# Expert block loop: rounding of the gated activations moved from VectorE to ScalarE, with a doubled buffer and re-timed weight remainders

A Trainium2 kernel in raw Bass, reviewed for correctness before it was run.

## The reference

~~~python
import numpy as np
import jax
import jax.numpy as jnp
def _softmax(x, axis=-1):
    return jax.nn.softmax(x, axis=axis)
def _gelu(x):
    return jax.nn.gelu(x, approximate=True)
def _silu(x):
    return jax.nn.silu(x)
def _sigmoid(x):
    return jax.nn.sigmoid(x)
def _layernorm(x, axis=-1, eps=1e-05):
    m = jnp.mean(x, axis=axis, keepdims=True)
    v = jnp.var(x, axis=axis, keepdims=True)
    return (x - m) / jnp.sqrt(v + eps)
def _scatter_add(tgt, idx, src, axis=0):
    return tgt.at[idx].add(src)
def _segment_sum(src, seg, n):
    return jax.ops.segment_sum(src, seg, n)
kernel_name = 'mk_flamingo_gated_d2_seqx_r4_d9bf8c'
def setup_inputs(seed: int=0):
    np.random.seed(seed)
    _w = jnp.asarray
    def _rec_inputs():
        import jax
        import jax.numpy as jnp
        _rk = jax.random.key(seed)
        x = -0.0003929 + 0.9999 * jax.random.normal(jax.random.fold_in(_rk, 1), (8, 512, 256), jnp.float32)
        _lenS = 512 - jax.random.randint(jax.random.fold_in(_rk, 7), (8,), 0, max(1, 512 // 4) + 1, jnp.int32)
        _lenS2 = 512 - jax.random.randint(jax.random.fold_in(_rk, 8), (8,), 0, max(1, 512 // 4) + 1, jnp.int32)
        _ctx_1024P = jax.random.normal(jax.random.fold_in(_rk, 11), (8, 16, 256), jnp.float32)
        _ctx_1024c = jax.random.dirichlet(jax.random.fold_in(_rk, 511), 0.3 * jnp.ones((16,), jnp.float32), (8, 512))
        _ctx_1024t = jnp.einsum('bsk,bkd->bsd', _ctx_1024c, _ctx_1024P)
        _ctx_1024t = _ctx_1024t * jax.lax.rsqrt(jnp.mean(jnp.square(_ctx_1024t)) + 1e-12) * 0.953939
        ctx_1024 = 2.81802e-05 + 1.00001 * (_ctx_1024t + 0.3 * jax.random.normal(jax.random.fold_in(_rk, 611), (8, 512, 256), jnp.float32))
        _validS = jnp.arange(512)[None, :] < _lenS[:, None]
        _validS2 = jnp.arange(512)[None, :] < _lenS2[:, None]
        _causal = jnp.tril(jnp.ones((512, 512), dtype=bool))
        mask_BxSxS2_ik0 = jnp.where(jnp.broadcast_to(_validS2[:, None, :], (8, 512, 512)), 0, 1).astype(jnp.int32)
        _g = jax.random.normal(jax.random.fold_in(_rk, 9001), (2, 2), jnp.float32)
        _g = jnp.sign(_g) * jnp.maximum(jnp.abs(_g), 1.0) + (_g == 0) * 1.0
        g_xattn = _g[0]
        g_ffn = _g[1]
        return (x, ctx_1024, mask_BxSxS2_ik0, g_xattn, g_ffn)
    x, ctx_1024, mask_BxSxS2_ik0, g_xattn, g_ffn = _rec_inputs()
    def _L0_xattn_setup():
        import jax, jax.numpy as jnp
        import numpy as np
        D_MODEL = 256
        NUM_HEADS = 16
        HEAD_DIM = D_MODEL // NUM_HEADS
        key = jax.random.key(seed)
        ks = jax.random.split(key, 11)
        B, S = (4, 1024)
        scale = 1.0 / np.sqrt(D_MODEL)
        inp = {'q': jax.random.normal(ks[0], (B, S, D_MODEL), jnp.float32), 'k': jax.random.normal(ks[1], (B, S, D_MODEL), jnp.float32), 'v': jax.random.normal(ks[2], (B, S, D_MODEL), jnp.float32), 'Wq': jax.random.normal(ks[3], (D_MODEL, D_MODEL), jnp.float32) * scale, 'bq': jax.random.normal(ks[4], (D_MODEL,), jnp.float32) * scale, 'Wk': jax.random.normal(ks[5], (D_MODEL, D_MODEL), jnp.float32) * scale, 'bk': jax.random.normal(ks[6], (D_MODEL,), jnp.float32) * scale, 'Wv': jax.random.normal(ks[7], (D_MODEL, D_MODEL), jnp.float32) * scale, 'bv': jax.random.normal(ks[8], (D_MODEL,), jnp.float32) * scale, 'Wo': jax.random.normal(ks[9], (D_MODEL, D_MODEL), jnp.float32) * scale, 'bo': jax.random.normal(ks[10], (D_MODEL,), jnp.float32) * scale}
        return inp
    _L0_xattn_all = _L0_xattn_setup()
    _L0_xattn_in = {k: v for k, v in _L0_xattn_all.items() if k in ('Wq', 'bq', 'Wk', 'bk', 'Wv', 'bv', 'Wo', 'bo')}
    del _L0_xattn_all
    def _L0_ffn_setup():
        import jax, jax.numpy as jnp
        import numpy as np
        EXP_W, MAN_W = (4, 3)
        EXP_MAC, MAN_MAC = (5, 10)
        B, S, D = (8, 512, 256)
        H = 4 * D
        def float_quantize(x, exp, man):
            bias = 2 ** (exp - 1) - 1
            min_exp = 1 - bias
            max_val = (2.0 - 2.0 ** (-man)) * 2.0 ** bias
            ax = jnp.abs(x)
            e = jnp.floor(jnp.log2(jnp.where(ax > 0, ax, 1.0)))
            e = jnp.maximum(e, float(min_exp))
            scale = jnp.exp2(e - man)
            q = jnp.round(x / scale) * scale
            q = jnp.where(jnp.abs(q) > max_val, jnp.sign(x) * jnp.inf, q)
            return jnp.where(ax == 0, x, q)
        key = jax.random.key(seed)
        k = jax.random.split(key, 5)
        return {'x': jax.random.normal(k[0], (B, S, D), dtype=jnp.float32), 'w1': jax.random.normal(k[1], (H, D), dtype=jnp.float32) * 0.02, 'b1': jax.random.normal(k[2], (H,), dtype=jnp.float32) * 0.02, 'w2': jax.random.normal(k[3], (D, H), dtype=jnp.float32) * 0.02, 'b2': jax.random.normal(k[4], (D,), dtype=jnp.float32) * 0.02}
    _L0_ffn_all = _L0_ffn_setup()
    _L0_ffn_in = {k: v for k, v in _L0_ffn_all.items() if k in ('w1', 'b1', 'w2', 'b2')}
    del _L0_ffn_all
    def _L1_xattn_setup():
        import jax, jax.numpy as jnp
        import numpy as np
        D_MODEL = 256
        HEADS = 16
        D_K = D_MODEL // HEADS
        LN_EPS = 1e-06
        NEG_INF = -1000000000.0
        def _layernorm(x, scale, bias):
            mu = jnp.mean(x, axis=-1, keepdims=True)
            var = jnp.var(x, axis=-1, keepdims=True)
            return (x - mu) * jax.lax.rsqrt(var + LN_EPS) * scale + bias
        key = jax.random.key(seed)
        ks = jax.random.split(key, 8)
        bs, sq, skv = (4, 512, 512)
        init = 1.0 / np.sqrt(D_MODEL)
        return {'kv': jax.random.normal(ks[0], (bs, skv, D_MODEL), jnp.float32), 'q': jax.random.normal(ks[1], (bs, sq, D_MODEL), jnp.float32), 'mask': jax.random.randint(ks[2], (bs, sq, skv), 0, 2, jnp.int32), 'Wq': jax.random.normal(ks[3], (D_MODEL, D_MODEL), jnp.float32) * init, 'bq': jnp.zeros((D_MODEL,), jnp.float32), 'Wk': jax.random.normal(ks[4], (D_MODEL, D_MODEL), jnp.float32) * init, 'bk': jnp.zeros((D_MODEL,), jnp.float32), 'Wv': jax.random.normal(ks[5], (D_MODEL, D_MODEL), jnp.float32) * init, 'bv': jnp.zeros((D_MODEL,), jnp.float32), 'qn_scale': jnp.ones((D_MODEL,), jnp.float32), 'qn_bias': jnp.zeros((D_MODEL,), jnp.float32), 'kn_scale': jnp.ones((D_MODEL,), jnp.float32), 'kn_bias': jnp.zeros((D_MODEL,), jnp.float32), 'vn_scale': jnp.ones((D_MODEL,), jnp.float32), 'vn_bias': jnp.zeros((D_MODEL,), jnp.float32), 'Wo': jax.random.normal(ks[6], (D_MODEL, D_MODEL), jnp.float32) * init, 'bo': jnp.zeros((D_MODEL,), jnp.float32)}
    _L1_xattn_all = _L1_xattn_setup()
    _L1_xattn_in = {k: v for k, v in _L1_xattn_all.items() if k in ('Wq', 'bq', 'Wk', 'bk', 'Wv', 'bv', 'qn_scale', 'qn_bias', 'kn_scale', 'kn_bias', 'vn_scale', 'vn_bias', 'Wo', 'bo')}
    del _L1_xattn_all
    def _L1_ffn_setup():
        import jax, jax.numpy as jnp
        import numpy as np
        HIDDEN = 256
        FFN = 1024
        NUM_EXPERTS = 8
        TOP_K = 2
        BATCH, SEQ = (2, 512)
        key = jax.random.key(seed)
        ks = jax.random.split(key, 6)
        s_h = 1.0 / np.sqrt(HIDDEN)
        s_f = 1.0 / np.sqrt(FFN)
        return {'hidden_states': jax.random.normal(ks[0], (BATCH, SEQ, HIDDEN), jnp.float32), 'gate_w': jax.random.uniform(ks[1], (HIDDEN, NUM_EXPERTS), jnp.float32, -s_h, s_h), 'gate_b': jax.random.uniform(ks[2], (NUM_EXPERTS,), jnp.float32, -s_h, s_h), 'w1': jax.random.uniform(ks[3], (NUM_EXPERTS, HIDDEN, FFN), jnp.float32, -s_h, s_h), 'w3': jax.random.uniform(ks[4], (NUM_EXPERTS, HIDDEN, FFN), jnp.float32, -s_h, s_h), 'w2': jax.random.uniform(ks[5], (NUM_EXPERTS, FFN, HIDDEN), jnp.float32, -s_f, s_f)}
    _L1_ffn_all = _L1_ffn_setup()
    _L1_ffn_in = {k: v for k, v in _L1_ffn_all.items() if k in ('gate_w', 'gate_b', 'w1', 'w3', 'w2')}
    del _L1_ffn_all
    return {'x': x, 'ctx_1024': ctx_1024, 'mask_BxSxS2_ik0': mask_BxSxS2_ik0, 'g_xattn': g_xattn, 'g_ffn': g_ffn, 'L0_xattn_Wq': _L0_xattn_in['Wq'], 'L0_xattn_bq': _L0_xattn_in['bq'], 'L0_xattn_Wk': _L0_xattn_in['Wk'], 'L0_xattn_bk': _L0_xattn_in['bk'], 'L0_xattn_Wv': _L0_xattn_in['Wv'], 'L0_xattn_bv': _L0_xattn_in['bv'], 'L0_xattn_Wo': _L0_xattn_in['Wo'], 'L0_xattn_bo': _L0_xattn_in['bo'], 'L0_ffn_w1': _L0_ffn_in['w1'], 'L0_ffn_b1': _L0_ffn_in['b1'], 'L0_ffn_w2': _L0_ffn_in['w2'], 'L0_ffn_b2': _L0_ffn_in['b2'], 'L1_xattn_Wq': _L1_xattn_in['Wq'], 'L1_xattn_bq': _L1_xattn_in['bq'], 'L1_xattn_Wk': _L1_xattn_in['Wk'], 'L1_xattn_bk': _L1_xattn_in['bk'], 'L1_xattn_Wv': _L1_xattn_in['Wv'], 'L1_xattn_bv': _L1_xattn_in['bv'], 'L1_xattn_qn_scale': _L1_xattn_in['qn_scale'], 'L1_xattn_qn_bias': _L1_xattn_in['qn_bias'], 'L1_xattn_kn_scale': _L1_xattn_in['kn_scale'], 'L1_xattn_kn_bias': _L1_xattn_in['kn_bias'], 'L1_xattn_vn_scale': _L1_xattn_in['vn_scale'], 'L1_xattn_vn_bias': _L1_xattn_in['vn_bias'], 'L1_xattn_Wo': _L1_xattn_in['Wo'], 'L1_xattn_bo': _L1_xattn_in['bo'], 'L1_ffn_gate_w': _L1_ffn_in['gate_w'], 'L1_ffn_gate_b': _L1_ffn_in['gate_b'], 'L1_ffn_w1': _L1_ffn_in['w1'], 'L1_ffn_w3': _L1_ffn_in['w3'], 'L1_ffn_w2': _L1_ffn_in['w2']}
def reference(x, ctx_1024, mask_BxSxS2_ik0, g_xattn, g_ffn, L0_xattn_Wq, L0_xattn_bq, L0_xattn_Wk, L0_xattn_bk, L0_xattn_Wv, L0_xattn_bv, L0_xattn_Wo, L0_xattn_bo, L0_ffn_w1, L0_ffn_b1, L0_ffn_w2, L0_ffn_b2, L1_xattn_Wq, L1_xattn_bq, L1_xattn_Wk, L1_xattn_bk, L1_xattn_Wv, L1_xattn_bv, L1_xattn_qn_scale, L1_xattn_qn_bias, L1_xattn_kn_scale, L1_xattn_kn_bias, L1_xattn_vn_scale, L1_xattn_vn_bias, L1_xattn_Wo, L1_xattn_bo, L1_ffn_gate_w, L1_ffn_gate_b, L1_ffn_w1, L1_ffn_w3, L1_ffn_w2):
    import jax
    import jax.numpy as jnp
    def _L0_xattn_ref(q, k, v, Wq, bq, Wk, bk, Wv, bv, Wo, bo):
        import jax, jax.numpy as jnp
        import numpy as np
        D_MODEL = 256
        NUM_HEADS = 16
        HEAD_DIM = D_MODEL // NUM_HEADS
        b, s, _ = q.shape
        Q = (q @ Wq + bq).reshape(b, s, NUM_HEADS, HEAD_DIM)
        K = (k @ Wk + bk).reshape(b, s, NUM_HEADS, HEAD_DIM)
        V = (v @ Wv + bv).reshape(b, s, NUM_HEADS, HEAD_DIM)
        score = jnp.einsum('bsid,bsjd->bsij', Q, K) / np.sqrt(HEAD_DIM)
        w = jax.nn.softmax(score, axis=-1)
        attn = jnp.einsum('bsij,bsjd->bsid', w, V).reshape(b, s, D_MODEL)
        return attn @ Wo + bo
    def _L0_ffn_ref(x, w1, b1, w2, b2):
        import jax, jax.numpy as jnp
        import numpy as np
        EXP_W, MAN_W = (4, 3)
        EXP_MAC, MAN_MAC = (5, 10)
        B, S, D = (8, 512, 256)
        H = 4 * D
        def float_quantize(x, exp, man):
            bias = 2 ** (exp - 1) - 1
            min_exp = 1 - bias
            max_val = (2.0 - 2.0 ** (-man)) * 2.0 ** bias
            ax = jnp.abs(x)
            e = jnp.floor(jnp.log2(jnp.where(ax > 0, ax, 1.0)))
            e = jnp.maximum(e, float(min_exp))
            scale = jnp.exp2(e - man)
            q = jnp.round(x / scale) * scale
            q = jnp.where(jnp.abs(q) > max_val, jnp.sign(x) * jnp.inf, q)
            return jnp.where(ax == 0, x, q)
        h = jax.nn.relu(jnp.einsum('bsd,hd->bsh', x, w1) + b1)
        hq = float_quantize(h, EXP_W, MAN_W)
        wq = float_quantize(w2, EXP_W, MAN_W)
        bq = float_quantize(b2, EXP_MAC, MAN_MAC)
        out = jnp.einsum('bsh,dh->bsd', hq, wq) + bq
        out = float_quantize(out, EXP_MAC, MAN_MAC)
        return out
    def _L1_xattn_ref(kv, q, mask, Wq, bq, Wk, bk, Wv, bv, qn_scale, qn_bias, kn_scale, kn_bias, vn_scale, vn_bias, Wo, bo):
        import jax, jax.numpy as jnp
        import numpy as np
        D_MODEL = 256
        HEADS = 16
        D_K = D_MODEL // HEADS
        LN_EPS = 1e-06
        NEG_INF = -1000000000.0
        def _layernorm(x, scale, bias):
            mu = jnp.mean(x, axis=-1, keepdims=True)
            var = jnp.var(x, axis=-1, keepdims=True)
            return (x - mu) * jax.lax.rsqrt(var + LN_EPS) * scale + bias
        bs = q.shape[0]
        query = _layernorm(q @ Wq + bq, qn_scale, qn_bias)
        key = _layernorm(kv @ Wk + bk, kn_scale, kn_bias)
        value = _layernorm(kv @ Wv + bv, vn_scale, vn_bias)
        query = query.reshape(bs, -1, HEADS, D_K).transpose(0, 2, 1, 3)
        key = key.reshape(bs, -1, HEADS, D_K).transpose(0, 2, 1, 3)
        value = value.reshape(bs, -1, HEADS, D_K).transpose(0, 2, 1, 3)
        scores = jnp.einsum('bhqd,bhkd->bhqk', query, key) / jnp.sqrt(jnp.asarray(D_K, query.dtype))
        m = mask[:, None, :, :]
        scores = jnp.where(m == 0, NEG_INF, scores)
        probs = jax.nn.softmax(scores, axis=-1)
        out = jnp.einsum('bhqk,bhkd->bhqd', probs, value)
        out = out.transpose(0, 2, 1, 3).reshape(bs, -1, D_MODEL)
        return out @ Wo + bo
    def _L1_ffn_ref(hidden_states, gate_w, gate_b, w1, w3, w2):
        import jax, jax.numpy as jnp
        import numpy as np
        HIDDEN = 256
        FFN = 1024
        NUM_EXPERTS = 8
        TOP_K = 2
        BATCH, SEQ = (2, 512)
        B, S, D = hidden_states.shape
        T = B * S
        x = hidden_states.reshape(T, D)
        logits = x @ gate_w + gate_b
        probs = jax.nn.softmax(logits.astype(jnp.float32), axis=-1)
        top_w, top_idx = jax.lax.top_k(probs, TOP_K)
        top_w = top_w / jnp.sum(top_w, axis=-1, keepdims=True)
        combine = jnp.zeros((T, NUM_EXPERTS), jnp.float32)
        combine = combine.at[jnp.arange(T)[:, None], top_idx].set(top_w)
        combine = combine.astype(x.dtype)
        h = jax.nn.silu(jnp.einsum('td,edf->tef', x, w1)) * jnp.einsum('td,edf->tef', x, w3)
        out_e = jnp.einsum('tef,efd->ted', h, w2)
        out = jnp.einsum('ted,te->td', out_e, combine)
        return out.reshape(B, S, D)
    x = x + jnp.tanh(g_xattn[0]) * _L0_xattn_ref(_layernorm(x, axis=-1), ctx_1024, ctx_1024, L0_xattn_Wq, L0_xattn_bq, L0_xattn_Wk, L0_xattn_bk, L0_xattn_Wv, L0_xattn_bv, L0_xattn_Wo, L0_xattn_bo)
    x = x + jnp.tanh(g_ffn[0]) * _L0_ffn_ref(_layernorm(x, axis=-1), L0_ffn_w1, L0_ffn_b1, L0_ffn_w2, L0_ffn_b2)
    x = x + jnp.tanh(g_xattn[1]) * _L1_xattn_ref(ctx_1024, _layernorm(x, axis=-1), mask_BxSxS2_ik0, L1_xattn_Wq, L1_xattn_bq, L1_xattn_Wk, L1_xattn_bk, L1_xattn_Wv, L1_xattn_bv, L1_xattn_qn_scale, L1_xattn_qn_bias, L1_xattn_kn_scale, L1_xattn_kn_bias, L1_xattn_vn_scale, L1_xattn_vn_bias, L1_xattn_Wo, L1_xattn_bo)
    x = x + jnp.tanh(g_ffn[1]) * _L1_ffn_ref(_layernorm(x, axis=-1), L1_ffn_gate_w, L1_ffn_gate_b, L1_ffn_w1, L1_ffn_w3, L1_ffn_w2)
    return x
_drawn_inputs = setup_inputs
def setup_inputs(seed=0):
    import zlib
    import numpy as np
    out = dict(_drawn_inputs(seed))
    spreads = {'g_ffn': (-1.0, 0.6),
     'L1_xattn_bq': (0.0, 0.416),
     'L1_xattn_bk': (0.0, 0.8),
     'L1_xattn_bv': (0.0, 0.1),
     'L1_xattn_qn_scale': (1.0, 0.2),
     'L1_xattn_qn_bias': (0.0, 0.452),
     'L1_xattn_kn_scale': (1.0, 0.2),
     'L1_xattn_kn_bias': (0.0, 0.8),
     'L1_xattn_vn_scale': (1.0, 0.2),
     'L1_xattn_vn_bias': (0.0, 0.1),
     'L1_xattn_bo': (0.0, 0.1)}
    factors = {'L0_xattn_bq': 4.147,
     'L0_xattn_bk': 4.001,
     'L0_xattn_bv': 3.472,
     'L0_ffn_b1': 7.862,
     'L0_ffn_b2': 4.206,
     'L1_ffn_gate_b': 5.338}
    for name, (base, spread) in spreads.items():
        noise = np.random.default_rng([zlib.crc32(name.encode()), seed]).standard_normal(out[name].shape)
        drawn = base * np.exp(spread * noise) if base else spread * noise
        out[name] = jnp.asarray(drawn.astype(out[name].dtype))
    for name, factor in factors.items():
        out[name] = (out[name] * factor).astype(out[name].dtype)
    return out
~~~

## The kernel before

This version passed the check below.

Parts that the change does not touch are left out, as marked.

~~~python
import concourse.bass as bass
from concourse import mybir
from contextlib import ExitStack
from itertools import islice
F32, BF16, F16, F8 = mybir.dt.float32, mybir.dt.bfloat16, mybir.dt.float16, mybir.dt.float8e4
F32R = mybir.dt.float32r
I32, U32 = mybir.dt.int32, mybir.dt.uint32
ALU, ACT, AX = mybir.AluOpType, mybir.ActivationFunctionType, mybir.AxisListType
P = 128
BATCH, SEQ, D = 8, 512, 256
T = BATCH * SEQ
NT = T // P
TPB = SEQ // P
KC = D // P
H, DH = 16, D // 16
FF = 1024
FC = FF // P
NE, TOPK = 8, 2
BLK = 256
NBLK = T * TOPK // BLK + NE - 1
ROWS = NBLK * BLK
BT = BLK // P
WIDE = D + 2
PER_ZERO = 6
# ... lines 25 to 40 left out
QK_A, QK_B, FOLD = 6, 5, 4
QK_OWN = DH - QK_A - QK_B
PV_OWN = 7
PV_POOL = H - PV_OWN
PAIR = 2 * P
NPAIR = FC // 2
def first_layer(nc, x, ctxT, g_xattn, g_ffn, W, F0, X, tg, ident_f, stats, mu_rs, xs_dram):
    Wq, bq, Wk, bk, Wv, bv, Wo, bo = W
    w1T, b1, w2T, b2 = F0
    with ExitStack() as ctx:
        sb = lambda n, s, d=F32: ctx.enter_context(nc.sbuf_tensor("a_" + n, s, d))
        sem = lambda n: ctx.enter_context(nc.semaphore("a_" + n))
# ... lines 53 to 96 left out
        ps = ctx.enter_context(nc.psum_tensor("a_ps", [P, 8, 512], F32))
# ... lines 98 to 126 left out
        PARTS_OF_X = (range(0, TPB), range(TPB, NT // 2), range(NT // 2, NT))
        ROUNDS = range(-3, NT + 7)
# ... lines 129 to 174 left out
        def _(pool):
# ... lines 176 to 186 left out
            def x_deviations(n):
# ... lines 188 to 190 left out
                pool.wait_ge(rstd_done, n + 1)
                pool.tensor_tensor(shift[:, tiles], shift[:, tiles], mu_rs[:, 1, tiles], ALU.mult).then_inc(shift_done, 1)
            def f_deviations(b):
                pair = slice(2 * b, 2 * b + 2)
                pool.wait_ge(f_stats, b + 1)
                pool.tensor_tensor(mu_rs[:, 1, pair], eps_t[:, pair], half[:, pair], ALU.pow).then_inc(f_rstd, 1)
                pool.wait_ge(f_rstd, b + 1)
                pool.tensor_tensor(shift[:, pair], shift[:, pair], mu_rs[:, 1, pair], ALU.mult).then_inc(f_shift, 1)
            def scores(t, block):
                pool.wait_ge(q_copied, t + 1)
                wait(pool, s_ps, t)
                pool.tensor_tensor(slices(pool_qk[:, 0:QK_A * H * H], QK_A), queries(q_sb[t % 2][:, 0:QK_A * H], QK_A),
                                   keys(k_sb[t % 2][:, QK_OWN * H:(QK_OWN + QK_A) * H], QK_A), ALU.mult).then_inc(a_made, 1)
                pool.tensor_tensor(slices(pool_qk[:, QK_A * H * H:], QK_B), queries(q_sb[t % 2][:, QK_A * H:], QK_B),
                                   keys(k_sb[t % 2][:, (QK_OWN + QK_A) * H:], QK_B), ALU.mult).then_inc(b_made, 1)
                if block is not None:
                    f_deviations(block)
# ... lines 208 to 211 left out
            def weighted(t):
                pool.wait_ge(e_ready, t + 1)
                wait(pool, pv_read, t)
                pool.tensor_tensor(heads(pool_pv[:, :], PV_POOL), probabilities(e_[t % 2][:, PV_OWN * H:], PV_POOL),
                                   values(v_sb[t % 3][:, :], PV_POOL), ALU.mult).then_inc(pv_made, 1)
            x_deviations(0)
            x_deviations(1)
# ... lines 219 to 228 left out
        def _(pe):
# ... lines 230 to 269 left out
            def hidden(b, n):
                pe.wait_ge(x_low, b + 1)
                wait(pe, h_act, FC * b + 2 * n)
                for k in range(2):
                    f = 2 * n + k
# ... lines 275 to 279 left out
            def f_project(t):
                b, j = t // 2, t % 2
                pe.wait_ge(h_act, FC * (b + 1))
                pe.wait_ge(y_used, min(t + 6, NT))
                wait(pe, f_used, t)
# ... lines 285 to 320 left out
        def _(act):
# ... lines 322 to 331 left out
            def xT_copy(t):
                act.wait_ge(xT_ps, t + 1)
                act.activation(xnT[:, :, :].rearrange("p c n -> p (c n)"), ps_T, ACT.Copy).then_inc(xT_sb, 1)
            def kv_copy(t):
                act.wait_ge(kv_ps, t + 1)
# ... lines 337 to 340 left out
                wait(act, pv_made, t - 2)
                act.activation(v_sb[t % 3][:, :], ps_kv[:, D:2 * D], ACT.Copy).then_inc(kv_sb, 1)
            def q_copy(t):
                act.wait_ge(q_ps, t + 1)
                act.activation(q_sb[t % 2][:, :], ps_q[:, QK_OWN * H:], ACT.Copy).then_inc(q_copied, 1)
            def oT_copy(t):
                act.wait_ge(oT_ps, t + 1)
                act.activation(oT[:, :, :].rearrange("p c n -> p (c n)"), ps_T, ACT.Copy).then_inc(oT_sb, 1)
            def exp(t):
                act.wait_ge(s_ready, t + 1)
# ... lines 351 to 367 left out
            def f_result(t):
                act.wait_ge(fy_ps, t + 1)
                act.activation(oq[:, :], ps_y, ACT.Copy).then_inc(f_cast, 1)
                act.wait_ge(f_cast, t + 1)
                act.activation(ps_y, oq[:, :], ACT.Copy, scale=tg[:, 2:3]).then_inc(f_out, 1)
            def f_high(b):
                act.wait_ge(fx_ps, b + 1)
                act.activation(x_hi[:, :, :].rearrange("p c n -> p (c n)"), ps_x, ACT.Copy).then_inc(x_high, 1)
            def f_weights():
                act.wait_ge(f_in, 4 * 16)
                act.activation(w1_hi[:, :, :], w1[:, :, :], ACT.Copy).then_inc(w1_high, 1)
                act.activation(w2q[:, :, :].rearrange("p f n -> p (f n)"), w2[:, :, :].rearrange("p f n -> p (f n)"),
                               ACT.Copy, saturate=False)
                act.activation(b2q[:, :], b2_row[:, :], ACT.Copy).then_inc(w2_cast, 1)
            for t in ROUNDS:
                if within(t + 2):
# ... lines 384 to 407 left out
        def _(dve):
# ... lines 409 to 420 left out
            def split_biases():
# ... lines 422 to 428 left out
                steps.wait()
                dve.tensor_tensor(part(2), bias_rest[:, :], part(1), ALU.subtract).then_inc(bias_split, 1)
            def own_scores(t):
                dve.wait_ge(q_copied, t + 1)
# ... lines 433 to 438 left out
            def largest(t):
# ... lines 440 to 442 left out
                steps.wait()
                dve.tensor_tensor(sm[:, :].rearrange("p (i j) -> p i j", i=H), s3, wide(mx), ALU.subtract).then_inc(s_ready, 1)
            def own_values(t):
                dve.wait_ge(e_ps, t + 1)
# ... lines 447 to 453 left out
            def other_values(t):
# ... lines 455 to 459 left out
                dve.tensor_tensor(by_head(on[t % 2][:, :]), by_head(ps_o), rden[:, :].unsqueeze(2).broadcast_to([P, H, DH]),
                                  ALU.mult).then_inc(o_ready, 1)
                dve.wait_ge(o_ready, t + 1)
            def update(t):
                dve.wait_ge(y_ps, t + 1)
                dve.scalar_tensor_tensor(out=X[:, t, :], in0=ps_y, scalar=tg[:, 0:1], in1=X[:, t, :],
                                         op0=ALU.mult, op1=ALU.add).then_inc(y_used, 1)
                dve.wait_ge(y_used, t + 1)
                steps.done(tile_stats(dve, X, stats, t))
# ... lines 469 to 480 left out
            def f_low(b):
                dve.wait_ge(x_high, b + 1)
                dve.tensor_tensor(x_lo[:, :, :].rearrange("p c n -> p (c n)"), ps_x,
                                  x_hi[:, :, :].bitcast(F32).rearrange("p c n -> p (c n)"), ALU.subtract).then_inc(x_low, 1)
            x_stats(0)
            split_biases()
            x_stats(1)
            dve.wait_ge(tanh_done, 1)
            for t in ROUNDS:
# ... lines 490 to 507 left out
                if t == -1:
                    dve.wait_ge(w1_high, 1)
                    dve.tensor_tensor(w1_lo[:, :, :], w1[:, :, :], w1_hi[:, :, :].bitcast(F32), ALU.subtract).then_inc(w1_low, 1)
                if within(t - 6):
                    f_update(t - 6)
# ... lines 513 to 518 left out
FIRST, OTHERS = range(0, TPB), range(TPB, NT)
# ... lines 520 to 531 left out
NEG = -2.0 ** 100
PARTS = 6
HROWS = PARTS * DH
MROWS = 3
GROUPS = H // 4
VW = DH + 1
UNITS = GROUPS * TPB
def cross_attention(nc, ctxT, mask, maskT, L1, X, tg, ident_f, stats, mu_rs):
    Wq, bq, Wk, bk, Wv, bv, qn_s, qn_b, kn_s, kn_b, vn_s, vn_b, Wo, bo = L1
    with ExitStack() as ctx:
        sb = lambda n, s, d=F32: ctx.enter_context(nc.sbuf_tensor("x_" + n, s, d))
        sem = lambda n: ctx.enter_context(nc.semaphore("x_" + n))
        two = lambda n, s, d=F32: [sb(f"{n}{p}", s, d) for p in range(2)]
        pair = lambda n: [sem(n + "0"), sem(n + "1")]
        QS = two("QS", [HROWS + MROWS, H, SEQ], BF16)
        KS = two("KS", [HROWS + MROWS, H, SEQ], BF16)
        V = two("V", [P, TPB, H, VW])
# ... lines 549 to 579 left out
        PT = two("PT", [P, 4, SEQ])
# ... lines 581 to 587 left out
        OT = sb("OT", [P, SEQ])
# ... lines 589 to 591 left out
        ps = ctx.enter_context(nc.psum_tensor("x_ps", [P, 8, 512], F32))
# ... lines 593 to 612 left out
        A_USES, B_USES = 4 * TPB + 32, 3 * TPB + 32
        P_AT, SPLIT_AT, T_AT = (0, 1, 3, 4), (1, 2, 4, 5), (2, 4, 5, 6)
# ... lines 615 to 620 left out
        FIRST_MAX = T_AT[-1] + 1
# ... lines 622 to 861 left out
        def _(act):
            def copy_xT(b, j):
                a = A_USES * b + a_use["p", j]
                act.wait_ge(a_ready, a + 1)
                act.activation(xnT[:, :, :].rearrange("p c n -> p (c n)"), ps_a[:, 0:D], ACT.Copy).then_inc(a_free, 1)
            def stack_k(b, j):
                n = TPB * b + j
# ... lines 869 to 873 left out
                act.activation(k_stack[:, :, 4, :], part(lo), ACT.Copy)
                act.activation(k_stack[:, :, 5, :], part(hi), ACT.Copy).then_inc(k_stacked, 1)
            def copy_k_stack(b, bp, j):
                a, bb = A_USES * b + a_use["t", j], B_USES * b + b_use["t", j]
                for h0, bank, ready, free, use in ((0, ps_a, a_ready, a_free, a + 1), (8, ps_b, b_ready, b_free, bb + 1)):
                    act.wait_ge(ready, use + 1)
                    act.activation(KS[bp][0:HROWS, h0:h0 + 8, j * P:(j + 1) * P],
                                   bank.bitcast(BF16)[0:HROWS, :].rearrange("p (h n) -> p h n", h=8),
                                   ACT.Copy).then_inc(free, 1)
            def prepare(b, bp, u):
                if u in T_AT:
# ... lines 885 to 889 left out
            def max_rows(b, bp, hf, q, use):
                act.wait_ge(m_ready, use + 1)
                act.activation(QS[bp][HROWS:HROWS + MROWS, 8 * hf:8 * hf + 8, q * P:(q + 1) * P],
                               ps_m.bitcast(BF16)[HROWS:HROWS + MROWS, :].rearrange("p (h n) -> p h n", h=8),
                               ACT.Copy).then_inc(m_free, 1)
            def exps(b, u):
                n = UNITS * b + u
# ... lines 897 to 901 left out
            def copy_o(b, g):
                act.wait_ge(pv_done, UNITS * b + TPB * (g + 1))
                k = GROUPS * b + g
                if not (isinstance(k, int) and k == 0):
                    act.wait_ge(o_norm, k)
                act.activation(OT[:, :], ps_o, ACT.Copy).then_inc(o_sb, 1)
            def step(b, bp, first, last):
                events, use = bank_m_events(first, last), m_base(b)
# ... lines 910 to 924 left out
            act.activation(scale3[:, 0, :], scale3[:, 0, :], ACT.Copy, scale=DH ** -0.5)
            act.activation(shift3[:, 0, :], shift3[:, 0, :], ACT.Copy, scale=DH ** -0.5).then_inc(scaled, 1)
            for u in range(FIRST_MAX):
                prepare(0, 0, u)
# ... lines 929 to 933 left out
        def _(dve):
# ... lines 935 to 946 left out
            steps.wait()
            dve.tensor_tensor(part(2), bias_rest, part(1), ALU.subtract).then_inc(bias_split, 1)
            before = steps.n
            dve.wait_ge(rstd_done, 1)
            dve.wait_ge(scaled, 1)
            PER_TILE = 11
            PER = PER_TILE * TPB + 8
            def normalise(b, j):
                n = TPB * b + j
                dve.tensor_scalar(xn[:, :], tile_of(X, n), col(mu_rs, 0, n), col(mu_rs, 1, n),
                                  ALU.subtract, ALU.mult).then_inc(xn_done, 1)
            def norms(b, bp, j, base):
                n, a, bb = TPB * b + j, A_USES * b + a_use["p", j], B_USES * b + b_use["p", j]
# ... lines 960 to 987 left out
                dve.scalar_tensor_tensor(out=V[bp][:, j, :, 0:DH], in0=by_head(z3[:, 2, :]), scalar=rs3[:, 2:3],
                                         in1=by_head(shift3[:, 2, :]), op0=ALU.mult, op1=ALU.add).then_inc(v_done, 1)
            def split(b, j, base):
                n = TPB * b + j
# ... lines 992 to 1000 left out
                steps.wait()
                dve.tensor_tensor(lo[:, :, :], rest[:, :, :], mid[:, :, :], ALU.subtract).then_inc(parts_done, 1)
                part = lambda t: t[:, 0, :].rearrange("p (h d) -> p h d", h=H)
                both = lambda t: part(t).unsqueeze(2).broadcast_to([P, H, 2, DH])
# ... lines 1005 to 1036 left out
            def maxima_parts(b, hf, base):
# ... lines 1038 to 1049 left out
                steps.wait()
                dve.tensor_tensor(m[:, :, :, 2], nr[:, :, :], m[:, :, :, 1], ALU.subtract).then_inc(maxima, 1)
            def invert_sums(b, g, use):
                dve.wait_ge(m_ready, use + 1)
# ... lines 1054 to 1056 left out
            def divide(b, bp, g, use):
                dve.wait_ge(m_ready, use + 1)
                dve.tensor_tensor(OTn[bp][:, g, :], OT[:, :], ps_m, ALU.mult).then_inc(m_free, 1)
                dve.wait_ge(m_free, use + 1)
                dve.sem_inc(o_norm, 1)
            def output(b, q, use):
                t = TPB * b + q
                dve.wait_ge(m_ready, use + 1)
                dve.scalar_tensor_tensor(out=tile_of(X, t), in0=ps_m[:, 0:D], scalar=tg[:, 1:2], in1=tile_of(X, t),
                                         op0=ALU.mult, op1=ALU.add).then_inc(m_free, 1)
                dve.wait_ge(m_free, use + 1)
                tile_stats(dve, X, stats, t)
# ... lines 1069 to 1106 left out
def experts(nc, M1, X, tg, ident_f, stats, mu_rs, xs, out):
    gate_w, gate_b, w1, w3, w2 = M1
    with ExitStack() as ctx:
        sb = lambda n, s, d=F32: ctx.enter_context(nc.sbuf_tensor("m_" + n, s, d))
        sem = lambda n: ctx.enter_context(nc.semaphore("m_" + n))
# ... lines 1112 to 1116 left out
        ps = ctx.enter_context(nc.psum_tensor("m_ps", [P, 8, 512], F32))
# ... lines 1118 to 1132 left out
        def high_part(act, j, p, n):
            act.wait_ge(w_raw_in[n], 16 * (j + 1))
            if not (isinstance(j, int) and j < 2):
                act.wait_ge(*((h_ps, FC * (j - 1)) if n < 2 else (y_ps, BT * (j - 1))))
            act.activation(w_hi[p][n][:, :, :], raw[n][:, :, :], ACT.Copy).then_inc(hi_done[n], 1)
        def low_part(eng, j, p, n):
            eng.wait_ge(hi_done[n], j + 1)
            eng.tensor_tensor(w_lo[p][n][:, :, :], raw[n][:, :, :], w_hi[p][n][:, :, :].bitcast(F32), ALU.subtract)\
                .then_inc(lo_done[n], 1)
        rows = out.rearrange("b s d -> (b s) d")
        with ExitStack() as route:
            sb = lambda n, s, d=F32: route.enter_context(nc.sbuf_tensor("r_" + n, s, d))
            sem_ = lambda n: route.enter_context(nc.semaphore("r_" + n))
            XN = sb("XN", [P, NT, WIDE])
# ... lines 1147 to 1159 left out
            L = sb("L", [P, NT, NE])
# ... lines 1161 to 1196 left out
            def _(pool):
# ... lines 1198 to 1200 left out
                pool.iota(token[:, :], pattern=[[P, NT]], base=0, channel_multiplier=1).then_inc(iotas, 1)
                pool.iota(starts_i[:, :, :], pattern=[[BLK, NBLK], [0, NE]], base=0, channel_multiplier=0).then_inc(iotas, 1)
                pool.wait_ge(consts, 2)
                pool.affine_select(out=before_b[:, :], in_=ones_b[:, :], compare_op=ALU.is_gt, fill=0.0,
# ... lines 1205 to 1249 left out
            def _(act):
                with act.Fori(0, NT // 2) as i:
                    for p in range(2):
                        act.wait_ge(xT_ps, 2 * i + p + 1)
                        act.activation(xT[p][:, :, :].rearrange("p c n -> p (c n)"), ps_x[p], ACT.Copy).then_inc(xT_sb, 1)
                act.wait_ge(gap, 1)
                act.activation(e2[:, :], dm[:, :], ACT.Exp).then_inc(e2_done, 1)
# ... lines 1257 to 1259 left out
            def _(dve):
# ... lines 1261 to 1264 left out
                def normalise(t, p):
                    for dst in (xn[p][:, :], XN[:, t, 0:D] if isinstance(t, int) else XN[:, bass.ds(t, 1), 0:D]):
                        dve.tensor_scalar(dst, tile_of(X, t), col(mu_rs, 0, t), col(mu_rs, 1, t),
                                          ALU.subtract, ALU.mult).then_inc(xn_done, 1)
                def logits(t, p):
                    dve.wait_ge(l_ps, t + 1)
# ... lines 1271 to 1301 left out
                best(L2, m2, i2, one2)
                dve.tensor_tensor(dm[:, :], m2[:, :], m1[:, :], ALU.subtract).then_inc(gap, 1)
                dve.tensor_tensor(cnt[:, :, :], one1[:, :, :], one2[:, :, :], ALU.add).then_inc(cnt_done, 1)
                dve.wait_ge(e2_done, 1)
                do(dve.tensor_scalar_add(den[:, :], e2[:, :], 1.0))
                do(dve.reciprocal(share[:, :], den[:, :]))
                do(dve.tensor_copy(XN[:, :, D + 1].bitcast(I32), token[:, :]))
                do(dve.tensor_scalar(coef[:, 0, :], share[:, :], tg[:, 3:4], None, ALU.mult))
                do(dve.tensor_tensor(coef[:, 1, :], coef[:, 0, :], e2[:, :], ALU.mult))
                dve.tensor_copy(XN[:, :, D], coef[:, 0, :]).then_inc(labelled, 1)
                dve.wait_ge(ranked, 1)
                do(dve.tensor_copy(tot[:, :, :].rearrange("p t e -> p (t e)"), ps_tot))
                do(dve.memset(pre[0][:, 0, :], 0.0))
                do(dve.tensor_copy(pre[0][:, 1:NT, :], tot[:, 0:NT - 1, :]))
                a, s = 0, 1
                while s < NT:
                    do(dve.tensor_copy(pre[1 - a][:, 0:s, :], pre[a][:, 0:s, :]))
                    do(dve.tensor_tensor(pre[1 - a][:, s:NT, :], pre[a][:, s:NT, :], pre[a][:, 0:NT - s, :], ALU.add))
                    a, s = 1 - a, 2 * s
                prior = pre[a]
                do(dve.tensor_tensor(total[:, :], prior[:, NT - 1, :], tot[:, NT - 1, :], ALU.add))
                do(dve.tensor_scalar_add(total_i[:, :], total[:, :], float(BLK - 1)))
                do(dve.tensor_scalar(padded_i[:, :], total_i[:, :], -BLK, None, ALU.bitwise_and))
                do(dve.tensor_copy(padded[:, :], padded_i[:, :]))
                do(dve.memset(off[0][:, 0:1], 0.0))
                do(dve.tensor_copy(off[0][:, 1:NE], padded[:, 0:NE - 1]))
                c, s = 0, 1
                while s < NE:
                    do(dve.tensor_copy(off[1 - c][:, 0:s], off[c][:, 0:s]))
                    do(dve.tensor_tensor(off[1 - c][:, s:NE], off[c][:, s:NE], off[c][:, 0:NE - s], ALU.add))
                    c, s = 1 - c, 2 * s
                do(dve.tensor_tensor(ends[:, :], off[c][:, :], padded[:, :], ALU.add))
                do(dve.tensor_tensor(tmp[:, :, :], prior[:, :, :], off[c][:, :].unsqueeze(1).broadcast_to([P, NT, NE]), ALU.add))
                do(dve.tensor_tensor(key[:, :, :], ps_rank.rearrange("p (t e) -> p t e", e=NE), tmp[:, :, :], ALU.add))
                for k, one in enumerate((one1, one2)):
                    do(dve.tensor_tensor(tmp[:, :, :], key[:, :, :], one[:, :, :], ALU.mult))
                    do(dve.tensor_reduce(rows_of[:, k, :], tmp[:, :, :], AX.X, ALU.add))
                do(dve.tensor_copy(pos[:, :, :], rows_of[:, :, :]))
                do(dve.tensor_tensor(past[:, :, :], starts[:, :, :], ends[0:1, :].unsqueeze(1).broadcast_to([1, NBLK, NE]), ALU.is_ge))
                do(dve.tensor_reduce(n_past[:, :], past[:, :, :], AX.X, ALU.add))
                dve.tensor_scalar(expert[:, :], n_past[:, :], float(NE - 1), None, ALU.min).then_inc(pos_done, 1)
                for n in range(3):
                    low_part(dve, 0, 0, n)
                dve.wait_ge(scattered, 16 * NT)
                dve.tensor_copy(XN[:, :, D], coef[:, 1, :]).then_inc(labelled, 1)
        with ExitStack() as run:
            sb = lambda n, s, d=F32: run.enter_context(nc.sbuf_tensor("e_" + n, s, d))
            sem_ = lambda n: run.enter_context(nc.semaphore("e_" + n))
            two = lambda n, s, d=F32: [sb(f"{n}{p}", s, d) for p in range(2)]
            pair = lambda n: [sem_(n + "0"), sem_(n + "1")]
            w_hi[1] = [sb(f"hi1_{n}", shapes[n], F32R) for n in range(3)]
            w_lo[1] = [sb(f"lo1_{n}", shapes[n], F32R) for n in range(3)]
            xb = two("x", [P, BT, WIDE])
            label = two("label", [P, BT, 2])
            x_hi, x_lo = two("x_hi", [P, KC, BLK], F32R), two("x_lo", [P, KC, BLK], F32R)
            silu = two("silu", [P, BLK])
            gated = sb("gated", [P, 2, BLK])
            g_hi, g_lo = sb("g_hi", [P, FC, BLK], F32R), sb("g_lo", [P, FC, BLK], F32R)
            yb = two("y", [P, BT, D])
            ps_x = [ps[:, p, :] for p in range(2)]
            ps_h = [ps[:, 2 + n, :] for n in range(4)]
            ps_y = [ps[:, 6 + n, 0:D] for n in range(2)]
            x_in, x_used = pair("x_in"), pair("x_used")
            x_hi_done, x_lo_done = sem_("x_hi_done"), sem_("x_lo_done")
            silu_done, gated_done, g_parts = sem_("silu_done"), sem_("gated_done"), sem_("g_parts")
            chain, y_left, y_out = sem_("chain"), sem_("y_left"), sem_("y_out")
            labelled, blanks, before_in = sem_("labelled"), sem_("blanks"), sem_("before_in")
            passed = sem_("passed")
            block = run.enter_context(nc.Block())
            LAST = NBLK - 1
            assert LAST % 2 == 0
            @block.sync
            def _(sp):
                def load(j, i, p):
                    if not (isinstance(j, int) and j < 2):
                        sp.wait_ge(x_used[p], i)
                        sp.wait_ge(labelled, j - 1)
                    sp.dma_start(xb[p][:, :, :], xs[bass.ds(j * BLK, BLK), :].rearrange("(n p) d -> p n d", p=P)).then_inc(x_in[p], 16)
                    if not (isinstance(j, int) and j < 2):
                        load_weights(sp, j)
                load(0, 0, 0)
                load(1, 0, 1)
                with sp.Fori(1, LAST // 2) as i:
                    for p in range(2):
                        load(2 * i + p, i, p)
                load(LAST, LAST // 2, 0)
            @block.gpsimd
            def _(pool):
                def tokens(p, n):
                    return bass.IndirectOffsetOnAxis(ap=label[p][:, n, 1:2].bitcast(I32), axis=0)
                def fetch(j, p):
                    pool.wait_ge(labelled, j + 1)
                    if not (isinstance(j, int) and j == 0):
                        pool.wait_ge(y_out, 16 * BT * j)
                    stand_alone(pool, passed)
                    for n in range(BT):
                        pool.indirect_dma_start(out=yb[p][:, n, :], out_offset=None, in_=rows, in_offset=tokens(p, n),
                                                bounds_check=T - 1, oob_is_err=False).then_inc(before_in, 16)
                def store(j, p):
                    pool.wait_ge(y_left, BT * (j + 1))
                    stand_alone(pool, passed)
                    for n in range(BT):
                        pool.indirect_dma_start(out=rows, out_offset=tokens(p, n), in_=yb[p][:, n, :], in_offset=None,
                                                bounds_check=T - 1, oob_is_err=False).then_inc(y_out, 16)
                for p in range(2):
                    pool.memset(yb[p][:, :, :], 0.0).then_inc(blanks, 1)
                pool.wait_ge(blanks, 2)
                fetch(0, 0)
                low_part(pool, 1, 1, 2)
                store(0, 0)
                fetch(1, 1)
                low_part(pool, 2, 0, 2)
                store(1, 1)
                with pool.Fori(1, LAST // 2) as i:
                    for p in range(2):
                        fetch(2 * i + p, p)
                        low_part(pool, 2 * i + p + 1, 1 - p, 2)
                        store(2 * i + p, p)
                fetch(LAST, 0)
                store(LAST, 0)
                pool.wait_ge(y_out, 16 * BT * NBLK)
            @block.tensor
            def _(pe):
                def turn(j, i, p):
                    pe.wait_ge(x_in[p], 16 * (i + 1))
                    if not (isinstance(j, int) and j == 0):
                        pe.wait_ge(x_lo_done, j)
                    for n in range(BT):
                        for c in range(KC):
                            mm = pe.transpose(ps_x[p][:, c * BLK + n * P:c * BLK + (n + 1) * P],
                                              xb[p][:, n, c * P:(c + 1) * P], ident_f[:, :])
                    mm.then_inc(x_used[p], 1)
                def three_passes(out, left, right, first, last):
                    for n, (a, b) in enumerate(((0, 1), (1, 0), (0, 0))):
                        mm = pe.matmul(out, left[a], right[b], start=first and n == 0, stop=last and n == 2)
                    return mm
                def hidden(j, i, p):
                    for n in range(2):
                        pe.wait_ge(lo_done[n], j + 1)
                    pe.wait_ge(x_lo_done, j + 1)
                    for f in range(FC):
                        if f >= 4:
                            pe.wait_ge(gated_done, FC * j + f - 3)
                        for n, at in ((0, 0), (1, BLK)):
                            for c in range(KC):
                                mm = three_passes(ps_h[f % 4][:, at:at + BLK],
                                                  [w[p][n][:, c, f * P:(f + 1) * P] for w in (w_hi, w_lo)],
                                                  [x_hi[p][:, c, :], x_lo[p][:, c, :]], c == 0, c == KC - 1)
                        mm.then_inc(h_ps, 1)
                def project(j, i, p):
                    pe.wait_ge(lo_done[2], j + 1)
                    if not (isinstance(j, int) and j == 0):
                        pe.wait_ge(y_left, BT * j)
                    for f0 in range(0, FC, 2):
                        pe.wait_ge(g_parts, FC // 2 * j + f0 // 2 + 1)
                        for n in range(BT):
                            for f in (f0, f0 + 1):
                                mm = three_passes(ps_y[n], [g[:, f, n * P:(n + 1) * P] for g in (g_hi, g_lo)],
                                                  [w[p][2][:, f, :] for w in (w_hi, w_lo)], f == 0, f == FC - 1)
                            if f0 == FC - 2:
                                mm.then_inc(y_ps, 1)
                turn(0, 0, 0)
                def two_blocks(i):
                    hidden(2 * i, i, 0)
                    turn(2 * i + 1, i, 1)
                    project(2 * i, i, 0)
                    hidden(2 * i + 1, i, 1)
                    turn(2 * i + 2, i + 1, 0)
                    project(2 * i + 1, i, 1)
                two_blocks(0)
                with pe.Fori(1, LAST // 2) as i:
                    two_blocks(i)
                hidden(LAST, LAST // 2, 0)
                project(LAST, LAST // 2, 0)
            @block.scalar
            def _(act):
                def x_high(j, i, p):
                    act.wait_ge(x_used[p], i + 1)
                    act.activation(x_hi[p][:, :, :].rearrange("p c n -> p (c n)"), ps_x[p], ACT.Copy).then_inc(x_hi_done, 1)
                def hidden(j, p, following=True):
                    for f in range(FC):
                        n = FC * j + f
                        act.wait_ge(h_ps, n + 1)
                        if not (isinstance(n, int) and n < 2):
                            act.wait_ge(gated_done, n - 1)
                        act.activation(silu[f % 2][:, :], ps_h[f % 4][:, 0:BLK], ACT.Silu).then_inc(silu_done, 1)
                        if f in (1, 3, 5) and following:
                            high_part(act, j + 1, 1 - p, f // 2)
                x_high(0, 0, 0)
                hidden(0, 0)
                x_high(1, 0, 1)
                with act.Fori(0, LAST // 2 - 1) as i:
                    hidden(2 * i + 1, 1)
                    x_high(2 * i + 2, i + 1, 0)
                    hidden(2 * i + 2, 0)
                    x_high(2 * i + 3, i + 1, 1)
                hidden(LAST - 1, 1)
                x_high(LAST, LAST // 2, 0)
                hidden(LAST, 0, False)
            @block.vector
            def _(dve):
                steps = Steps(dve, chain)
                def x_low(j, p):
                    dve.wait_ge(x_hi_done, j + 1)
                    dve.tensor_tensor(x_lo[p][:, :, :].rearrange("p c n -> p (c n)"), ps_x[p],
                                      x_hi[p][:, :, :].bitcast(F32).rearrange("p c n -> p (c n)"), ALU.subtract)\
                        .then_inc(x_lo_done, 1)
                    if not (isinstance(j, int) and j < 2):
                        dve.wait_ge(y_out, 16 * BT * (j - 1))
                    dve.tensor_copy(label[p][:, :, :].bitcast(I32), xb[p][:, :, D:WIDE].bitcast(I32)).then_inc(labelled, 1)
                    if not (isinstance(j, int) and j == 0):
                        low_part(dve, j, p, 1)
                def gate(j, i, p, following=True):
                    steps.start(FC // 2 * j)
                    for f in range(0, FC, 2):
                        for k in range(2):
                            n = FC * j + f + k
                            dve.wait_ge(silu_done, n + 1)
                            dve.tensor_tensor(gated[:, k, :], silu[k][:, :], ps_h[(f + k) % 4][:, BLK:2 * BLK], ALU.mult)\
                                .then_inc(gated_done, 1)
                        dve.wait_ge(gated_done, n + 1)
                        steps.done(dve.tensor_copy(g_hi[:, f:f + 2, :], gated[:, :, :]))
                        steps.wait()
                        dve.tensor_tensor(g_lo[:, f:f + 2, :], gated[:, :, :], g_hi[:, f:f + 2, :].bitcast(F32), ALU.subtract)\
                            .then_inc(g_parts, 1)
                        if f == 0 and following:
                            low_part(dve, j + 1, 1 - p, 0)
                        dve.wait_ge(g_parts, FC // 2 * j + f // 2 + 1)
                def add_y(j, p):
                    dve.wait_ge(before_in, 16 * BT * (j + 1))
                    for n in range(BT):
                        dve.wait_ge(y_ps, BT * j + n + 1)
                        dve.scalar_tensor_tensor(out=yb[p][:, n, :], in0=ps_y[n], scalar=label[p][:, n, 0:1], in1=yb[p][:, n, :],
                                                 op0=ALU.mult, op1=ALU.add).then_inc(y_left, 1)
                x_low(0, 0)
                gate(0, 0, 0)
                x_low(1, 1)
                add_y(0, 0)
                gate(1, 0, 1)
                x_low(2, 0)
                add_y(1, 1)
                with dve.Fori(1, LAST // 2) as i:
                    gate(2 * i, i, 0)
                    x_low(2 * i + 1, 1)
                    add_y(2 * i, 0)
                    gate(2 * i + 1, i, 1)
                    x_low(2 * i + 2, 0)
                    add_y(2 * i + 1, 1)
                gate(LAST, LAST // 2, 0, False)
                add_y(LAST, 0)
def layers(nc, x, ctxT, mask, maskT, g_xattn, g_ffn, L0, F0, L1, M1, out):
    xs = nc.dram_tensor("expert_in", (ROWS, WIDE), F32, kind="Internal").ap()
    with ExitStack() as ctx:
        sb = lambda n, s, d=F32: ctx.enter_context(nc.sbuf_tensor(n, s, d))
        X = sb("X", [P, NT, D])
        tg = sb("tanh_g", [P, 4])
        ident_f = sb("ident_f", [P, P])
        stats = sb("stats", [P, NT, 6])
        mu_rs = sb("mu_rs", [P, 2, NT])
        first_layer(nc, x, ctxT, g_xattn, g_ffn, L0, F0, X, tg, ident_f, stats, mu_rs, xs)
        cross_attention(nc, ctxT, mask, maskT, L1, X, tg, ident_f, stats, mu_rs)
        experts(nc, M1, X, tg, ident_f, stats, mu_rs, xs, out)
def kernel(**inputs):
    import numpy as np
    import concourse.bacc as bacc
    from concourse.bass_utils import run_bass_kernel_spmd
    nc = bacc.Bacc("TRN2", target_bir_lowering=False, num_devices=1)
    arrays = {}
    def dram(name, a):
        a = np.ascontiguousarray(a)
        arrays[f"in_{name}_dram"] = a
        return nc.dram_tensor(f"in_{name}_dram", a.shape, mybir.dt.from_np(a.dtype), kind="ExternalInput").ap()
    def group(prefix, names):
# ... lines 1575 to 1578 left out
    out = nc.dram_tensor("out_0_dram", (BATCH, SEQ, D), F32, kind="ExternalOutput").ap()
# ... lines 1580 to 1595 left out
~~~

## The change

The change takes load off VectorE in the expert loop. ScalarE now rounds each pair of gated chunks into `g_hi`, and VectorE only multiplies the gate and subtracts to get `g_lo`, one pair behind, so that the rounding overlaps the next pair's products. `gated` becomes two buffers to hold both pairs, and a new semaphore `g_high` replaces the VectorE step chain. The low part of the second weight moves from `x_low` into the previous block's `gate`, so it is ready before the next block's hidden matmuls.

~~~diff
--- before.py
+++ after.py
@@ -1354,18 +1354,18 @@
             xb = two("x", [P, BT, WIDE])
             label = two("label", [P, BT, 2])
             x_hi, x_lo = two("x_hi", [P, KC, BLK], F32R), two("x_lo", [P, KC, BLK], F32R)
             silu = two("silu", [P, BLK])
-            gated = sb("gated", [P, 2, BLK])
+            gated = two("gated", [P, 2, BLK])
             g_hi, g_lo = sb("g_hi", [P, FC, BLK], F32R), sb("g_lo", [P, FC, BLK], F32R)
             yb = two("y", [P, BT, D])
             ps_x = [ps[:, p, :] for p in range(2)]
             ps_h = [ps[:, 2 + n, :] for n in range(4)]
             ps_y = [ps[:, 6 + n, 0:D] for n in range(2)]
             x_in, x_used = pair("x_in"), pair("x_used")
             x_hi_done, x_lo_done = sem_("x_hi_done"), sem_("x_lo_done")
             silu_done, gated_done, g_parts = sem_("silu_done"), sem_("gated_done"), sem_("g_parts")
-            chain, y_left, y_out = sem_("chain"), sem_("y_left"), sem_("y_out")
+            g_high, y_left, y_out = sem_("g_high"), sem_("y_left"), sem_("y_out")
             labelled, blanks, before_in = sem_("labelled"), sem_("blanks"), sem_("before_in")
             passed = sem_("passed")
             block = run.enter_context(nc.Block())
             LAST = NBLK - 1
@@ -1477,17 +1477,23 @@
             def _(act):
                 def x_high(j, i, p):
                     act.wait_ge(x_used[p], i + 1)
                     act.activation(x_hi[p][:, :, :].rearrange("p c n -> p (c n)"), ps_x[p], ACT.Copy).then_inc(x_hi_done, 1)
+                def gated_high(j, k):
+                    act.wait_ge(gated_done, FC * j + 2 * k + 2)
+                    act.activation(g_hi[:, 2 * k:2 * k + 2, :], gated[k % 2][:, :, :], ACT.Copy).then_inc(g_high, 1)
                 def hidden(j, p, following=True):
                     for f in range(FC):
                         n = FC * j + f
                         act.wait_ge(h_ps, n + 1)
                         if not (isinstance(n, int) and n < 2):
                             act.wait_ge(gated_done, n - 1)
                         act.activation(silu[f % 2][:, :], ps_h[f % 4][:, 0:BLK], ACT.Silu).then_inc(silu_done, 1)
+                        if f in (2, 4, 6):
+                            gated_high(j, f // 2 - 1)
                         if f in (1, 3, 5) and following:
                             high_part(act, j + 1, 1 - p, f // 2)
+                    gated_high(j, FC // 2 - 1)
                 x_high(0, 0, 0)
                 hidden(0, 0)
                 x_high(1, 0, 1)
                 with act.Fori(0, LAST // 2 - 1) as i:
@@ -1499,35 +1505,32 @@
                 x_high(LAST, LAST // 2, 0)
                 hidden(LAST, 0, False)
             @block.vector
             def _(dve):
-                steps = Steps(dve, chain)
                 def x_low(j, p):
                     dve.wait_ge(x_hi_done, j + 1)
                     dve.tensor_tensor(x_lo[p][:, :, :].rearrange("p c n -> p (c n)"), ps_x[p],
                                       x_hi[p][:, :, :].bitcast(F32).rearrange("p c n -> p (c n)"), ALU.subtract)\
                         .then_inc(x_lo_done, 1)
                     if not (isinstance(j, int) and j < 2):
                         dve.wait_ge(y_out, 16 * BT * (j - 1))
                     dve.tensor_copy(label[p][:, :, :].bitcast(I32), xb[p][:, :, D:WIDE].bitcast(I32)).then_inc(labelled, 1)
-                    if not (isinstance(j, int) and j == 0):
-                        low_part(dve, j, p, 1)
                 def gate(j, i, p, following=True):
-                    steps.start(FC // 2 * j)
-                    for f in range(0, FC, 2):
-                        for k in range(2):
-                            n = FC * j + f + k
-                            dve.wait_ge(silu_done, n + 1)
-                            dve.tensor_tensor(gated[:, k, :], silu[k][:, :], ps_h[(f + k) % 4][:, BLK:2 * BLK], ALU.mult)\
+                    for k in range(FC // 2):
+                        for n in range(2):
+                            f = 2 * k + n
+                            dve.wait_ge(silu_done, FC * j + f + 1)
+                            dve.tensor_tensor(gated[k % 2][:, n, :], silu[n][:, :], ps_h[f % 4][:, BLK:2 * BLK], ALU.mult)\
                                 .then_inc(gated_done, 1)
-                        dve.wait_ge(gated_done, n + 1)
-                        steps.done(dve.tensor_copy(g_hi[:, f:f + 2, :], gated[:, :, :]))
-                        steps.wait()
-                        dve.tensor_tensor(g_lo[:, f:f + 2, :], gated[:, :, :], g_hi[:, f:f + 2, :].bitcast(F32), ALU.subtract)\
-                            .then_inc(g_parts, 1)
-                        if f == 0 and following:
-                            low_part(dve, j + 1, 1 - p, 0)
-                        dve.wait_ge(g_parts, FC // 2 * j + f // 2 + 1)
+                        if k:
+                            remainder(j, k - 1)
+                        if k in (0, 2) and following:
+                            low_part(dve, j + 1, 1 - p, k // 2)
+                    remainder(j, FC // 2 - 1)
+                def remainder(j, k):
+                    dve.wait_ge(g_high, FC // 2 * j + k + 1)
+                    dve.tensor_tensor(g_lo[:, 2 * k:2 * k + 2, :], gated[k % 2][:, :, :], g_hi[:, 2 * k:2 * k + 2, :].bitcast(F32), ALU.subtract)\
+                        .then_inc(g_parts, 1)
                 def add_y(j, p):
                     dve.wait_ge(before_in, 16 * BT * (j + 1))
                     for n in range(BT):
                         dve.wait_ge(y_ps, BT * j + n + 1)
~~~

## The check

The check is the build for the chip, then a run in the instruction-level simulator with its race detector on. The run must end, and the outputs must be finite and agree with the reference within bounds. The ways it can end:

A. it passes
B. a data race: two accesses to the same memory (SBUF, PSUM or DRAM) that nothing orders, a PSUM bank conflict among them
C. a semaphore race: a wait that different increments can meet, or an increment or clear that is not ordered with a wait and can change what the wait sees
D. deadlock or hang: instructions wait on each other for ever, whether the build finds the cycle, the simulator stops, or the run times out
E. NaN or inf turns up in an output or on the way
F. wrong values: finite, but they differ from the reference by more than the check allows
G. a read of memory that was never written or still holds another tile's data, or an access out of bounds
H. the build refuses the kernel: no space, an operand or instruction that the hardware rules do not allow, or a check of the builder such as low-precision accumulation
I. the chip stops the program with an error

## The review, before the run

**Semaphore counts.** `gated_done` rises 8 per block. `gated_high(j, k)` waits for `FC * j + 2 * k + 2`, which is both chunks of pair k. `g_high` rises 4 per block (after silu 2, 4, 6 and at the end), and `remainder` waits for `FC // 2 * j + k + 1`. `g_parts` still rises 4 per block, as `project` expects. Each of the three has one incrementing engine. Safe.

**Deadlock, one block.**
- Silu 2 needs one product, and `gated_high(j, 0)` needs two. VectorE issues both before it waits for silu 2.
- `remainder(j, 0)` follows products 2 and 3 and needs only `gated_high(j, 0)`, which ScalarE runs before silu 3.
- `low_part(..., 1)` at k = 2 needs `hi_done[1]`, set after silu 3.
- `high_part(.., 2)` after silu 5 needs `y_ps` of block j-1, which PE finished before `hidden(j)`.
- The last `gated_high` needs products 6 and 7, issued before the last `remainder`.

No cycle found.

**Moved weight part.** `lo_done[1]` is raised for blocks 1 to LAST by `gate(0..LAST-1)`; block 0 is still done in routing. Overwriting `w_lo[1-p][1]` is covered: `high_part` waited for `h_ps >= FC * j`, so its earlier reader has finished. Safe.

**`g_hi`, `g_lo`.** PE waits for `g_parts`. VectorE raises it after `g_high`, so ScalarE's write is ordered transitively. Reuse in the next block runs from the last `g_parts` through `project(j)`, `hidden(j+1)`, `h_ps` and silu to `gated_high`. Safe.

**PSUM banks.** VectorE reads `ps_h[f % 4]` after `silu_done`. PE rewrites the bank after `gated_done >= FC*j+f-3`, or in the next block after `project`. Safe.

**`gated`, read after write.** `remainder` reads what VectorE wrote, but `g_high` implies ScalarE saw `gated_done`, so the write is complete. Safe.

**`gated`, write after read.** ScalarE's read of pair k-2 is closed by the `g_high` wait in `remainder(j, k-2)`. VectorE's own read is not closed.
- At k = 1, `remainder(j, 0)` reads `gated[0]`. The next VectorE compute instruction is the k = 2, n = 0 product, which writes `gated[0][:, 0, :]`.
- The only wait between them is `silu_done >= FC*j+5`. ScalarE reached that through `h_ps` and `gated_done >= FC*j+3`. PE's `hidden` waits only for `gated_done` here. None of these includes `g_parts`.
- `remainder(j, 1)` and the k = 3 products on `gated[1]` have the same shape, with one `low_part` between and no completion wait.
- Across blocks it is closed, because PE waits for every `g_parts` before `hidden(j+1)`.

The old code ended each pair with `dve.wait_ge(g_parts, FC // 2 * j + f // 2 + 1)`. No VectorE instruction reads `g_lo`, so that wait served only this reuse of `gated`. Two buffers do not replace it: both pairs are live at once, and the reuse directly follows the read.

The Trainium skill (VectorE: DVE Perf Modes) says the DRAIN that follows every VectorE instruction does not make a same-engine read-after-write safe. It reports no such measurement for write-after-read. An in-order stream would probably give right values, so the outcome depends on whether the detector accepts program order on one engine. The deleted wait is evidence that it does not, though it may only have been caution.

**Space.** The extra `gated` is 2 KiB per partition. The visible expert-phase buffers sum to about 192 KiB. The Trainium skill (SBUF — State Buffer) gives about 208 KiB usable, so it should fit; some allocations are not shown.

**Dtypes and numerics.** ScalarE Copy into F32R already produces `w_hi` and `x_hi`, and the subtraction is the same. Shapes `[P, 2, BLK]` match. `remainder` is defined before `gate` is first called. `chain` and `steps` have no remaining user in this scope.

**Least trust:** `remainder(j, k-2)` against the product written to `gated[k % 2]` at k.

Chances: A 42%, B 49%, C 1%, D 2%, E 1%, F 1%, G 1%, H 2%, I 1%.

Forecast: B.

## The result

The version failed with a data race.

~~~text
RaceCondition: Single-core race (core 0)
WRITE(e_gated0) without proper synchronization with prior op READ(e_gated0) which is DVE instruction #2877, but this WRITE is only synchronized with DVE instructions through #2875.
Prior Instruction I-15093 : DVE TensorTensor wait:S[e_g_high]>=1 out=[dt.float32r@e_g_lo_set:[[2048, 128], [1, 512]]] in=[dt.float32@e_gated0_set:[[512, 128], [1, 512]], dt.float32@e_g_hi_set:[[2048, 128], [1, 512]]] op=AluOpType.subtract  update:S[e_g_parts]++1
Current Instruction I-15095 : DVE TensorTensor wait:S[e_silu_done]>=5 out=[dt.float32@e_gated0_set:[[512, 128], [1, 256]]] in=[dt.float32@e_silu0_set:[[256, 128], [1, 256]], dt.float32@m_ps_set+1280:[[4096, 128], [1, 256]]] op=AluOpType.mult  update:S[e_gated_done]++1
~~~

## The repair

A later version passed the same check. Against the failing version:

~~~diff
--- before.py
+++ after.py
@@ -1510,18 +1510,20 @@
                     dve.wait_ge(x_hi_done, j + 1)
                     dve.tensor_tensor(x_lo[p][:, :, :].rearrange("p c n -> p (c n)"), ps_x[p],
                                       x_hi[p][:, :, :].bitcast(F32).rearrange("p c n -> p (c n)"), ALU.subtract)\
                         .then_inc(x_lo_done, 1)
                     if not (isinstance(j, int) and j < 2):
                         dve.wait_ge(y_out, 16 * BT * (j - 1))
                     dve.tensor_copy(label[p][:, :, :].bitcast(I32), xb[p][:, :, D:WIDE].bitcast(I32)).then_inc(labelled, 1)
                 def gate(j, i, p, following=True):
                     for k in range(FC // 2):
+                        if k > 1 or not (isinstance(j, int) and j == 0):
+                            dve.wait_ge(g_parts, FC // 2 * j + k - 1)
                         for n in range(2):
                             f = 2 * k + n
                             dve.wait_ge(silu_done, FC * j + f + 1)
                             dve.tensor_tensor(gated[k % 2][:, n, :], silu[n][:, :], ps_h[f % 4][:, BLK:2 * BLK], ALU.mult)\
                                 .then_inc(gated_done, 1)
                         if k:
                             remainder(j, k - 1)
                         if k in (0, 2) and following:
                             low_part(dve, j + 1, 1 - p, k // 2)
~~~

## Why

**The fault.** `gate` writes the pair buffer with `dve.tensor_tensor(gated[k % 2][:, n, :], ...)`. Two pairs later it writes the same buffer again. Between the two, VectorE itself reads the buffer in `remainder`: `dve.tensor_tensor(g_lo[...], gated[k % 2][:, :, :], ...)`. Within a block, no wait orders that read before the second write.

**The trip.** The message counts out to block 0.
- The prior instruction waits for `e_g_high>=1`, which is `FC // 2 * j + k + 1` with j = 0 and k = 0. So it is `remainder(0, 0)`, reading all of `gated[0]`.
- The current instruction waits for `e_silu_done>=5`, which is `FC * j + f + 1` with f = 4. So it is the product for k = 2, n = 0.
- Its PSUM operand is `m_ps_set+1280`. That is bank 2 (`ps_h[0]`, offset 1024) plus `BLK` = 256, which agrees.
- It writes 256 columns of `gated0`, the first half of what `remainder(0, 0)` read.

**What the wait on `silu_done` proves.** ScalarE runs silu 4 after `act.wait_ge(gated_done, n - 1)`, which is 3. Three products complete means f = 0, 1 and 2. PE's wait before f = 4 is weaker, at `FC*j+f-3` = 1.

VectorE's compute order at k = 1 is product f = 2, product f = 3, `remainder(0, 0)`. If the tool numbers these consecutively, they are #2875, #2876 and #2877. That agrees with "only synchronized with DVE instructions through #2875". The read is two instructions beyond what the wait proves.

The version before ended each pair with `dve.wait_ge(g_parts, FC // 2 * j + f // 2 + 1)`. The change deleted it, and the second buffer does not replace it. Pair k-2's remainder is issued after the products of pair k-1, with at most one `low_part` between it and pair k's first write.

**The repair.** It adds `dve.wait_ge(g_parts, FC // 2 * j + k - 1)` before the products of pair k.
- In block 0, k = 2 waits for 1, which is `remainder(0, 0)`. k = 3 waits for 2, which is `remainder(0, 1)`.
- In later blocks, k = 0 waits for 4j - 1 and k = 1 for 4j. These are the previous block's last two remainders.
- The guard leaves out k = 0 and 1 of block 0, where VectorE has read neither buffer yet.
- Every remainder waited for is already issued earlier in VectorE's own order, so the wait adds no cycle.

This is a real order: the write now starts after the read has completed. It does not merely quiet the check.

By the code, the waits at k = 0 and 1 of later blocks look redundant. PE passes every `g_parts` wait of `project(j)` before `hidden(j+1)`, and that leads through `h_ps` to `silu_done`. The wait at k = 3 is needed on the same count as at k = 2: silu 6 proves five products, and `remainder(0, 1)` comes after the sixth. Neither claim was run alone.

`gated_high`, the `g_high` counts, the moved `low_part` and the removed `Steps` chain are unchanged in the repaired version, which passed, and have no part in the fault.

The evidence does not settle whether the values would have been wrong, since the run stopped at the race.

## On a chip

Nothing shown establishes harm: the reported read and write are consecutive compute instructions on one engine, and no run of this version compared values. The Trainium skill (VectorE: DVE Perf Modes) measures stale data for an unguarded same-engine read after a write, but reports nothing for a write after a read. The run shows only that the checker objects.

## The review in hindsight

The review forecast B and named the pair that the tool reported, `remainder(j, 0)` against the k = 2, n = 0 product. The deciding step was to list what the only wait in between carries: "ScalarE reached that through `h_ps` and `gated_done >= FC*j+3`", then "None of these includes `g_parts`". Asking what the deleted `g_parts` wait had been for gave it the second piece of evidence.

It left 42% on a pass, because it could not tell whether the detector accepts program order on one engine for a write after a read. It said so openly, and nothing in the changed lines settled it.

The argument could have gone one step further. Three products done means f = 2, which stands two compute instructions before the remainder in VectorE's order, so the gap could be stated as a number, as the tool later did.

Its closures for the semaphore counts, deadlock, `g_hi`/`g_lo` and space agree with the repaired version, which passed with those lines unchanged.

## What to carry to other kernels

When a change deletes an engine's wait on its own semaphore, find every buffer that wait protected, including ones that the engine both reads and later overwrites. In this run the race detector did not take program order on VectorE as ordering a write after a read. A second buffer does not by itself replace a wait: check whether anything else before the reuse proves that the last read is complete. Convert each remaining wait into the last instruction it proves, and compare that with the reader's place in the order.
